# A change to a kernel

A Trainium2 kernel in raw Bass. Each change is traced through the code before it is run; then its result is given, and at the end why.

## The inputs

From the reference program:

~~~python
kernel_name = 'mk_audio_tower_d4_tok_audfeat512_r4_8f405a'
~~~

The reference program's inputs, by name, type and shape:

~~~text
x: float32 [64, 250, 24]
L0_tok_W: float32 [128, 120]
L0_tok_b: float32 [128]
L0_tok_gamma: float32 [128]
L0_tok_beta: float32 [128]
L0_attn_Lambda_re: float32 [128, 64]
L0_attn_Lambda_im: float32 [128, 64]
L0_attn_P: float32 [128, 64, 2]
L0_attn_B: float32 [128, 64, 2]
L0_attn_C: float32 [128, 64, 2]
L0_attn_D: float32 [128]
L0_attn_log_step: float32 [128]
L0_ffn_W_router: float32 [128, 32]
L0_ffn_b_router: float32 [32]
L0_ffn_W_up: float32 [8, 128, 341]
L0_ffn_b_up: float32 [8, 341]
L0_ffn_W_down: float32 [32, 341, 128]
L0_ffn_b_down: float32 [32, 128]
L1_attn_li_Win: float32 [128, 128]
L1_attn_li_Wrec: float32 [128, 128]
L1_attn_li_tau: float32 [128]
L1_attn_li_b: float32 [128]
L1_attn_li_Wout: float32 [128, 128]
L1_attn_re_Wq: float32 [128, 128]
L1_attn_re_Wk: float32 [128, 128]
L1_attn_re_Wv: float32 [128, 128]
L1_attn_re_Wo: float32 [128, 128]
L1_attn_re_bo: float32 [128]
L1_attn_re_theta: float32 [8]
L1_attn_re_gnw: float32 [128]
L1_attn_re_gnb: float32 [128]
L1_attn_la_Wq: float32 [128, 128]
L1_attn_la_bq: float32 [128]
L1_attn_la_Wk: float32 [128, 128]
L1_attn_la_bk: float32 [128]
L1_attn_la_Wv: float32 [128, 128]
L1_attn_la_bv: float32 [128]
L1_attn_la_Wo: float32 [128, 128]
L1_attn_la_bo: float32 [128]
L1_attn_rt_W1: float32 [32, 128]
L1_attn_rt_b1: float32 [32]
L1_attn_rt_W2: float32 [3, 32]
L1_attn_rt_b2: float32 [3]
L1_attn_fusion_w: float32 [3]
L1_attn_ln_w: float32 [128]
L1_attn_ln_b: float32 [128]
L1_ffn_gate_w: float32 [128, 16]
L1_ffn_w1: float32 [16, 128, 512]
L1_ffn_b1: float32 [16, 512]
L1_ffn_w2: float32 [16, 512, 128]
L1_ffn_b2: float32 [16, 128]
L1_ffn_sw1: float32 [128, 512]
L1_ffn_sb1: float32 [512]
L1_ffn_sw2: float32 [512, 128]
L1_ffn_sb2: float32 [128]
L2_attn_W_slow: float32 [2576, 128]
L2_attn_W_out: float32 [128, 512]
L2_attn_ln_gamma: float32 [128]
L2_attn_ln_beta: float32 [128]
L2_ffn_Wg: float32 [128, 8]
L2_ffn_W1: float32 [8, 128, 256]
L2_ffn_b1: float32 [8, 256]
L2_ffn_W2: float32 [8, 256, 128]
L2_ffn_b2: float32 [8, 128]
L3_attn_pos_emb: float32 [1, 511, 128]
L3_attn_Wq: float32 [128, 128]
L3_attn_bq: float32 [128]
L3_attn_Wk: float32 [128, 128]
L3_attn_bk: float32 [128]
L3_attn_Wv: float32 [128, 128]
L3_attn_bv: float32 [128]
L3_attn_Wp: float32 [128, 128]
L3_attn_bp: float32 [128]
L3_attn_Wo: float32 [128, 128]
L3_attn_bo: float32 [128]
L3_attn_pos_bias_u: float32 [8, 16]
L3_attn_pos_bias_v: float32 [8, 16]
L3_ffn_Wg: float32 [128, 16]
L3_ffn_bg: float32 [16]
L3_ffn_We: float32 [16, 128, 128]
L3_ffn_be: float32 [16, 128]
~~~

## The kernel

This version passes the check below. Parts that the changes do not touch are left out, as marked.

~~~python
import concourse.bass as bass
from concourse import mybir
from contextlib import ExitStack, contextmanager
F32 = mybir.dt.float32
BF16 = mybir.dt.bfloat16
I32 = mybir.dt.int32
U32 = mybir.dt.uint32
ALU = mybir.AluOpType
ACT = mybir.ActivationFunctionType
AX = mybir.AxisListType
B = 64
TIN = 250
DIN = 24
CTX = 5
T = TIN - CTX + 1
# ... lines 16 to 18 left out
NT = N // HT
# ... lines 20 to 26 left out
        self.eng, self.sem, self.n = eng, sem, 0
# ... lines 28 to 41 left out
    def sb(self, name, shape, dt=F32):
        return self.ctx.enter_context(self.nc.sbuf_tensor(f"{self.name}_{name}", shape, dt))
    def ps(self, name, shape, dt=F32):
        return self.ctx.enter_context(self.nc.psum_tensor(f"{self.name}_{name}", shape, dt))
    def sem(self, name):
        s = self.ctx.enter_context(self.nc.semaphore(f"{self.name}_{name}"))
        self.sems.append(s)
        return s
# ... lines 50 to 72 left out
def consts_stage(nc, st, ident):
    ready = st.sem("ident_ready")
    with st.step() as block:
        @block.gpsimd
        def _(pool):
            nc.gpsimd.memset(ident[:], 0.0).then_inc(ready, 1)
            pool.wait_ge(ready, 1)
            nc.gpsimd.affine_select(out=ident[:], in_=ident[:], compare_op=ALU.not_equal, fill=1.0,
                                    base=0, pattern=[[-1, 128]], channel_multiplier=1).then_inc(ready, 1)
# ... lines 82 to 108 left out
        s_sq = st.sem("squared")
        s_var = st.sem("var_ready")
        s_rt = st.sem("root_ready")
        V = nc.vector
# ... lines 113 to 222 left out
def ln_stage(nc, c, name, src, dst, dstT, second=None):
    NG, NB = NT // CT, 5
    with Stage(nc, name) as st:
# ... lines 226 to 238 left out
        s_x = st.sem("x_ready")
        s_tp = st.sem("transposed")
        s_cp = st.sem("xT_ready")
        if second is not None:
            gb = st.sb("gb", [HT, 2, D])
            z = [st.sb(f"z{q}", [HT, CT, D]) for q in range(2)]
            s_z = st.sem("z_ready")
            s_vz = st.sem("z_var_ready")
            s_qz = st.sem("z_root_ready")
        V = nc.vector
# ... lines 249 to 388 left out
def s4_kernel_stage(nc, c, Lre, Lim, P, Bm, C, Dv, log_step, cos, sin, dre, dim, kpad):
    with Stage(nc, "s4k") as st:
# ... lines 391 to 407 left out
        S = st.sb("S", [HT, 2, 2, SN, 8])
# ... lines 409 to 420 left out
        s_sq = st.sem("squared")
        s_sm = st.sem("sums_copied")
        s_out = st.sem("stored")
# ... lines 424 to 543 left out
        with st.step() as block:
            @block.vector
            def _(dve):
# ... lines 547 to 551 left out
                W = [x[:] for x in w]
# ... lines 553 to 590 left out
def s4_conv_stage(nc, c, kpad, H, h_out, xn, xnT):
    NG, NB = NT // CT, 3
    with Stage(nc, "s4c") as st:
        U = st.sb("U", [HT, B, 2, D])
# ... lines 595 to 612 left out
        V = nc.vector
        Uf = U[:].rearrange("p b c d -> p (b c) d")
# ... lines 615 to 697 left out
    with Stage(nc, "lnf") as st:
# ... lines 699 to 710 left out
        s_x = st.sem("x_ready")
# ... lines 712 to 714 left out
        V = nc.vector
# ... lines 716 to 781 left out
def route_stage(nc, c, name, E, cap, xnT, Wr, br, xp, idx_out, cum, ends):
# ... lines 783 to 785 left out
    G = cap // HT
# ... lines 787 to 789 left out
    with Stage(nc, name) as st:
        L = st.sb("L", [HT, TC, E, C])
# ... lines 792 to 801 left out
        before = st.sb("before", [128, 128])
# ... lines 803 to 825 left out
        s_mx = st.sem("max_taken")
        s_ex = st.sem("exp_done")
        s_pr = st.sem("probability")
        s_lg = st.sem("gates_copied")
        s_out = st.sem("stored")
# ... lines 831 to 844 left out
        V = nc.vector
# ... lines 846 to 1003 left out
    G = cap // HT
# ... lines 1005 to 1028 left out
        s_g = [st.pool_sem(f"gathered{k}") for k in range(NX)]
# ... lines 1030 to 1037 left out
        V = nc.vector
# ... lines 1039 to 1149 left out
def shared_stage(nc, c, xnT, sw1, sb1, sw2, sb2, h, h_out, F=512):
# ... lines 1151 to 1153 left out
    with Stage(nc, "shared") as st:
# ... lines 1155 to 1164 left out
        s_x = [st.sem(f"x_loaded{i}") for i in range(NB)]
        s_in = [st.sem(f"h_loaded{i}") for i in range(NB)]
        s_out = [st.sem(f"stored{i}") for i in range(NB)]
# ... lines 1168 to 1247 left out
NH = 8
# ... lines 1249 to 1260 left out
        s_out = st.sem("stored")
# ... lines 1262 to 1284 left out
        S = st.sb("S", [D, B, T])
# ... lines 1286 to 1309 left out
        s_out = st.sem("stored")
        V = nc.vector
# ... lines 1312 to 1408 left out
def mix_weights_stage(nc, c, xnT, W1, b1, W2, b2, fusion, wgt):
    R = D // 4
    with Stage(nc, "mixw") as st:
# ... lines 1412 to 1426 left out
        s_x = st.sem("ready")
        s_act = st.sem("act")
        s_out = st.sem("stored")
        V = nc.vector
        with st.step() as block:
            @block.sync
            def _(sp):
# ... lines 1434 to 1438 left out
                xv = xnT.rearrange("p (b t) -> p b t", b=B)
# ... lines 1440 to 1479 left out
    P = nc.gpsimd
# ... lines 1481 to 1483 left out
        own(P.affine_select(out=v, in_=v, compare_op=ALU.is_ge, fill=0.0, base=0, pattern=[[-HD, NH], [0, wd]], channel_multiplier=1))
        own(P.affine_select(out=v, in_=v, compare_op=ALU.is_ge, fill=0.0, base=HD - 1, pattern=[[HD, NH], [0, wd]], channel_multiplier=-1))
PARTS = (slice(0, 112), slice(112, HT))
def retention_stage(nc, c, xnT, liqT, wt, vecs, theta, wgt, h, h_out):
    G = 16
    HW_ = HD + 1
    KX = D + NH
    with Stage(nc, "ret") as st:
        WOUT, RQ, RK, RV, RO, LQ, LK, LV, LO = range(9)
# ... lines 1493 to 1510 left out
        bc = st.sb("bc", [HT, G, D])
        bt = st.sb("bt", [HT, G, D])
        QM = st.sb("QM", [D, 2, T])
        KT = st.sb("KT", [D, T])
# ... lines 1515 to 1525 left out
        mx = [st.sb(f"mx{k}", [HT, 2, NH]) for k in range(2)]
# ... lines 1527 to 1542 left out
        s_x = [st.sem(f"loaded{k}") for k in range(2)]
        s_lq = st.sem("liquid_loaded")
        s_hb = st.sem("h_loaded")
        s_g = st.sem("product_done")
        s_da = st.sem("act_read")
        s_dd = st.sem("dve_read")
        s_mx = st.sem("max_ready")
        s_ex = st.sem("exp_done")
# ... lines 1551 to 1554 left out
        s_sq = st.sem("squared")
# ... lines 1556 to 1563 left out
        s_out = st.sem("stored")
        V, P = nc.vector, nc.gpsimd
# ... lines 1566 to 1625 left out
        order = [("Q", 0), ("V", 0), ("L", 0)]
# ... lines 1627 to 1637 left out
        with nc.Fori(0, B // G) as i, st.step() as block:
# ... lines 1639 to 1654 left out
            def _(pe):
                def mm(o_, l, r, first=True, last=True):
                    return nc.tensor.matmul(o_, l, r, start=first, stop=last)
                def free(*job):
                    n = at[job]
                    if n >= 4:
                        if on_act[n - 4]:
                            pe.wait_ge(s_da, act_upto(*order[n - 4]))
                        else:
                            pe.wait_ge(s_dd, dve_upto(*order[n - 4]))
                    return ring[n % 4]
# ... lines 1666 to 1731 left out
                def outs(j):
                    p = free("O", j)
                    pe.wait_ge(s_li, j + 1)
                    pe.wait_ge(s_da, act_upto("X", j))
# ... lines 1736 to 1762 left out
            def _(dve):
                own = Chain(dve, s_own)
                full = [D, 2, T]
                def projected(j):
# ... lines 1767 to 1769 left out
                    V.tensor_copy(KT[:], p[:, 1, 0:T]).then_inc(s_dd, 1)
# ... lines 1771 to 1788 left out
                    V.tensor_tensor(sv, slot("S", j, q)[0:HT, :, 0:2 * wd].rearrange("p b (a s) -> p b a s", a=2),
                                    dm[:, f, None, None, 0:wd].to_broadcast([HT, 2, 2, wd]), ALU.mult).then_inc(s_dd, 1)
# ... lines 1791 to 1795 left out
                def maxed(j, f):
                    m = mx[j % 2][:, f, :]
                    own(V.tensor_reduce(m, sc[j % 2][f][:], AX.X, ALU.max))
                    V.tensor_scalar(m, m, -1.0, None, ALU.mult).then_inc(s_mx, 1)
# ... lines 1800 to 1813 left out
                def centred(j):
# ... lines 1815 to 1821 left out
                    V.tensor_tensor(co[:], pv[:, :, :, 0:HD], mu[:].unsqueeze(3).to_broadcast([HT, 2, NH, HD]), ALU.subtract).then_inc(s_dd, 1)
# ... lines 1823 to 1836 left out
                def fused(j):
# ... lines 1838 to 1841 left out
                    V.tensor_tensor(fu[j % 2][:], p[0:HT, 0, 0:2 * D].rearrange("p (f d) -> p f d", f=2),
                                    bc[:, j, None, :].to_broadcast([HT, 2, D]), ALU.add).then_inc(s_dd, 1)
# ... lines 1844 to 1851 left out
                def added(j):
# ... lines 1853 to 1856 left out
                    for f in range(2):
                        V.scalar_tensor_tensor(fu[j % 2][:, f, :], fu[j % 2][:, f, :], mv[j % 2][:, f, 0:1], wv[:, 0, :],
                                               ALU.subtract, ALU.mult).then_inc(s_own, 1)
# ... lines 1860 to 1865 left out
                for j in range(G + 2):
                    front, mid, tail = j < G, 1 <= j <= G, j >= 2
# ... lines 1868 to 1898 left out
            def _(pool):
# ... lines 1900 to 1904 left out
                P.tensor_tensor(bc[:], bc[:], bt[:], ALU.add).then_inc(s_bc, 1)
# ... lines 1906 to 1908 left out
            def _(act):
                def exped(j, f):
                    act.wait_ge(s_mx, 2 * j + f + 1)
# ... lines 1912 to 1914 left out
                    ins.then_inc(s_ex, 1)
# ... lines 1916 to 1925 left out
                def turned(j, q):
# ... lines 1927 to 1933 left out
                    nc.scalar.activation(dst, src, ACT.Copy).then_inc(s_da, 1)
                def squared(j):
# ... lines 1936 to 1946 left out
                def turned_out(j):
                    p = slot("X", j)
                    act.wait_ge(s_g, at["X", j] + 1)
                    for k in range(2):
                        ins = nc.scalar.activation(oT[:, k].rearrange("p f t -> p (f t)"), p[:, k, 0:T], ACT.Copy, scale=mw[:, j, 1 + k:2 + k])
                    ins.then_inc(s_da, 1)
                elu_parts(0)
                for j in range(G + 2):
# ... lines 1955 to 1959 left out
                    if 1 <= j <= G:
                        squared(j - 1)
# ... lines 1962 to 1969 left out
FH = 8
FD = 64
SL = B
PROJ = FH * (5 * FD + 2)
KW = FH * FD
def slow_weights_stage(nc, c, W, dst, Wout, dst_out):
    NR = 5 * KW // 128
    with Stage(nc, "slow") as st:
# ... lines 1978 to 1981 left out
        tp = [st.ps(f"tp{i}", [D, 4, 128]) for i in range(2)]
# ... lines 1983 to 1985 left out
        s_out = st.sem("stored")
        HR = 5 * FD + 2
        src_kind = [0, 1, 3, 2, 4]
        with st.step() as block:
            @block.sync
            def _(sp):
                for n in range(NR):
                    kind, hp = divmod(n, 4)
                    for a in range(2):
                        r = (2 * hp + a) * HR + src_kind[kind] * FD
                        sp.dma_start(w[a * FD:(a + 1) * FD, n, :], W[r:r + FD, :]).then_inc(s_in, 16)
                for hd in range(FH):
                    r = hd * HR + 5 * FD
                    sp.dma_start(w[2 * hd:2 * hd + 2, NR, :], W[r:r + 2, :]).then_inc(s_in, 16)
                sp.dma_start(wo[:], Wout.rearrange("o (c k) -> o c k", c=4)).then_inc(s_in, 16)
                sp.wait_ge(s_cp, NR + 5)
                sp.dma_start(dst[:, 0:5 * KW], wt[:, 0:NR, :].rearrange("p n k -> p (n k)")).then_inc(s_out, 16)
                sp.dma_start(dst[:, 5 * KW:PROJ], wt[:, NR, 0:2 * FH]).then_inc(s_out, 16)
# ... lines 2004 to 2006 left out
            def _(pe):
                pe.wait_ge(s_in, 16 * (2 * NR + FH + 1))
                for n in range(NR + 5):
# ... lines 2010 to 2013 left out
                    elif n == NR:
                        ins = nc.tensor.transpose(tp[n % 2][:, 0, 0:2 * FH], w[0:2 * FH, n, :], c.ident[0:2 * FH, 0:2 * FH])
                    else:
                        ins = nc.tensor.transpose(tp[n % 2][:, 0, :], wo[:, n - NR - 1, :], c.ident[:])
                    ins.then_inc(s_tp, 1)
            @block.vector
            def _(dve):
                for n in range(NR + 5):
                    dve.wait_ge(s_tp, n + 1)
                    if n < NR:
                        ins = nc.vector.tensor_copy(wt[:, n, :], tp[n % 2][:, 0, :])
                    elif n == NR:
                        ins = nc.vector.tensor_copy(wt[:, n, 0:2 * FH], tp[n % 2][:, 0, 0:2 * FH])
                    else:
                        ins = nc.vector.tensor_copy(wot[:, n - NR - 1, :], tp[n % 2][:, 0, :])
                    ins.then_inc(s_cp, 1)
def delta_stage(nc, c, xT, wslow, kr, ur, zz):
    with Stage(nc, "delta") as st:
        X = st.sb("X", [D, SL, T])
        W = st.sb("W", [D, PROJ])
        xc = st.sb("xc", [D, 2, SL])
        QK = st.sb("QK", [128, 5, KW])
        sb_ = st.sb("sb", [128, FH, 2])
        mx = st.sb("mx", [128, 3 * FH])
        sm = st.sb("sm", [128, 3 * FH])
        KT = st.sb("KT", [128, 12, 128])
        maskL = st.sb("maskL", [128, 128])
# ... lines 2041 to 2057 stand in the diff
        s_g = st.sem("product_done")
        s_e = st.sem("product_copied")
        s_m = st.sem("product_masked")
        s_be = st.sem("beta_ready")
        s_mx = st.sem("max_ready")
        s_sh = st.sem("shifted")
        s_ex = st.sem("exp_done")
# ... lines 2065 to 2233 stand in the diff
                                r = slice((1 + kk) * FH, (2 + kk) * FH)
                                V.tensor_tensor(sm[:, r], sm[:, r], sb_[:, :, kk], ALU.mult).then_inc(s_own, 1)
                            own.n += 2
                            dve.wait_ge(s_own, own.n)
                            V.tensor_copy(sm[:, 0:1], sm[:, 0:1]).then_inc(s_sm, 1)
# ... lines 2239 to 2270 stand in the diff
                xv = xT.rearrange("p (b t) -> p b t", b=B)
                for k in range(8):
                    sp.dma_start(X[:, 8 * k:8 * k + 8, :], xv[:, 8 * k:8 * k + 8, :]).then_inc(s_w, 16)
                sp.dma_start(W[:], wslow[:, :]).then_inc(s_w, 16)
                sp.wait_ge(s_w, 16 * 9)
            @block.gpsimd
            def _(pool):
                own = Chain(pool, s_own)
                own(nc.gpsimd.memset(maskZ[:], 1.0))
                own(nc.gpsimd.memset(maskZ[0:64, 64:128], 0.0))
                own(nc.gpsimd.memset(maskZ[64:128, 0:64], 0.0))
                own(nc.gpsimd.affine_select(out=maskU[:], in_=maskZ[:], compare_op=ALU.is_gt, fill=0.0, base=0,
                                            pattern=[[1, 128]], channel_multiplier=-1))
                own(nc.gpsimd.affine_select(out=maskL[:], in_=maskZ[:], compare_op=ALU.is_gt, fill=0.0, base=0,
                                            pattern=[[-1, 128]], channel_multiplier=1))
                own(nc.gpsimd.affine_select(out=maskZ[:], in_=maskZ[:], compare_op=ALU.is_ge, fill=0.0, base=0,
                                            pattern=[[1, 128]], channel_multiplier=-1))
# ... lines 2288 to 2300 stand in the diff
    GROUPS = ((0, 62), (62, 61))
    TG = 62
    CP = 2 * TG
    WQ = 16 * 34
    with Stage(nc, "recur") as st:
        K = [st.sb(f"K{a}", [CP, SL, FD]) for a in range(2)]
        U = [st.sb(f"U{a}", [128, TG, FD]) for a in range(2)]
        Hh = [st.sb(f"H{a}", [CP, SL, FD]) for a in range(2)]
        pr = [st.sb(f"pr{a}", [CP, SL, FD]) for a in range(2)]
        W = [st.sb(f"W{a}", [128, 4 * WQ]) for a in range(2)]
        par = st.sb("par", [128, 2])
        e = [st.sb(f"e{a}", [CP, FD]) for a in range(2)]
        w = [st.sb(f"w{a}", [CP, SL, 2]) for a in range(2)]
        dot = [st.sb(f"dot{a}", [CP, SL]) for a in range(2)]
        mx = [st.sb(f"mx{a}", [CP, 1]) for a in range(2)]
        rs = [st.sb(f"rs{a}", [CP, 1]) for a in range(2)]
        ri = [st.sb(f"ri{a}", [CP, 1]) for a in range(2)]
        wT = [st.ps(f"wT{a}", [128, 512]) for a in range(2)]
        acc = [st.ps(f"acc{a}", [128, 512]) for a in range(2)]
        s_in = [st.sem(f"loaded{k}") for k in range(NL)]
        s_own = [st.sem(f"own{a}") for a in range(2)]
        s_dot = [st.sem(f"dots{a}") for a in range(2)]
        s_tr = [st.sem(f"turned{a}") for a in range(2)]
        s_dg = [st.sem(f"spread{a}") for a in range(2)]
        s_sum = [st.sem(f"summed{a}") for a in range(2)]
        s_mx = [st.sem(f"max{a}") for a in range(2)]
        s_ex = [st.sem(f"exp{a}") for a in range(2)]
        s_out = st.sem("stored")
        V = nc.vector
        with st.step() as block:
            @block.vector
            def _(dve):
                for a in range(2):
                    V.memset(W[a][:], 0.0).then_inc(s_own[0], 1)
                V.tensor_reduce(par[:], c.ident[:].rearrange("p (s h) -> p h s", h=2), AX.X, ALU.add).then_inc(s_own[0], 1)
                dve.wait_ge(s_own[0], 3)
        with nc.Fori(0, FH // 2) as i, nc.Fori(0, 2) as half, st.step() as block:
            @block.sync
            def _(sp):
                chains = lambda t, a: t[i, bass.ds(half * HT + GROUPS[a][0], GROUPS[a][1])].rearrange("t h s d -> (t h) s d")
                for k in range(NL):
                    r = slice(k * SC, (k + 1) * SC)
                    for a, (t0, tg) in enumerate(GROUPS):
                        for p in (slice(0, 112), slice(112, 2 * tg)):
                            sp.dma_start(K[a][p, r, :], chains(kr, a)[p, r, :]).then_inc(s_in[k], 16)
                            sp.dma_start(Hh[a][p, r, :], chains(zz, a)[p, r, :]).then_inc(s_in[k], 16)
                        sp.dma_start(U[a][2 * SC * k:2 * SC * (k + 1), 0:tg, :],
                                     ur[i].rearrange("s h t d -> (s h) t d")[2 * SC * k:2 * SC * (k + 1), bass.ds(half * HT + t0, tg), :]).then_inc(s_in[k], 16)
                for k in range(NL):
                    r = slice(k * SC, (k + 1) * SC)
                    for a, (t0, tg) in enumerate(GROUPS):
                        sp.wait_ge(s_mx[a], (k + 1) * SC)
                        for p in (slice(0, 112), slice(112, 2 * tg)):
                            sp.dma_start(hs[i].rearrange("s t h d -> (t h) s d")[bass.ds(half * (2 * HT) + 2 * t0 + p.start, p.stop - p.start), r, :],
# ... lines 2355 to 2357 left out
            def _(act):
                def spread(a, t):
                    n, tg = t + 1, GROUPS[a][1]
                    act.wait_ge(s_tr[a], n)
                    nc.scalar.activation(W[a][0:2 * n, 0:34 * TG].rearrange("p (m x) -> p m x", x=34)[:, 0:tg, 0:2],
                                         wT[a][0:2 * n, 0:2 * tg].rearrange("p (m h) -> p m h", h=2), ACT.Copy).then_inc(s_dg[a], 1)
                def exped(a, t):
                    cp = 2 * GROUPS[a][1]
                    act.wait_ge(s_mx[a], t + 1)
                    nc.scalar.activation(e[a][0:cp], Hh[a][0:cp, t, :], ACT.Exp, bias=mx[a][0:cp, 0:1],
                                         accum_out=rs[a][0:cp, 0:1]).then_inc(s_ex[a], 1)
# ... lines 2369 to 2376 left out
            def _(pe):
                for t in range(SL):
                    n = t + 1
                    for a, (t0, tg) in enumerate(GROUPS):
# ... lines 2381 to 2387 left out
                        for j in range(16):
                            for q in range(4):
                                m = 16 * q + j
                                if m < tg:
                                    ins = nc.tensor.matmul(acc[a][32 * q:32 * q + 32, 0:FD], W[a][0:2 * n, WQ * q + 32 * j:WQ * q + 32 * j + 32],
                                                           U[a][0:2 * n, m, :], start=(j == 0), stop=(j == 15 or m + 1 == tg))
                        ins.then_inc(s_sum[a], 1)
            @block.vector
            def _(dve):
                own = [Chain(dve, s_own[a]) for a in range(2)]
                def dots(a, t):
                    n, cp = t + 1, 2 * GROUPS[a][1]
                    if t:
                        dve.wait_ge(s_ex[a], t)
                    V.tensor_tensor(pr[a][0:cp, 0:n, :], K[a][0:cp, 0:n, :], e[a][0:cp, None, :].to_broadcast([cp, n, FD]), ALU.mult).then_inc(s_own[a], 1)
# ... lines 2403 to 2410 left out
                def finish(a, t):
# ... lines 2412 to 2414 left out
                    V.tensor_reduce(mx[a][0:cp], Hh[a][0:cp, t, :], AX.X, ALU.max, negate=True).then_inc(s_mx[a], 1)
# ... lines 2416 to 2427 left out
def delta_out_stage(nc, c, hs, wout, xn, h, h_out):
    NG, NB = B // 2, 3
    EDGE = (slice(0, 112), slice(112, HT))
    with Stage(nc, "dout") as st:
# ... lines 2432 to 2441 left out
        s_out = [st.sem(f"stored{q}") for q in range(NB)]
# ... lines 2443 to 2454 left out
        with st.step() as block:
# ... lines 2456 to 2502 left out
            def _(act):
                for n in range(4 * NG):
# ... lines 2505 to 2507 left out
                    nc.scalar.activation(tT[n % 2][:], tp[n % 4][:, :, 0:HT], ACT.Copy).then_inc(s_cp, 1)
# ... lines 2509 to 2525 left out
def choice_stage(nc, c, xn, xnT, Wg, W1, b1, W2, b2, h, h_out):
    NQ, NB = NT // CT, 4
    NP, NL = B // 2, 3
    EDGE = (slice(0, 112), slice(112, HT))
    with Stage(nc, "choice") as st:
        L = st.sb("L", [HT, 2, B, CE])
# ... lines 2532 to 2549 left out
        P = [st.sb(f"P{i}", [HT, 2, 2, CE, CS]) for i in range(2)]
# ... lines 2551 to 2555 left out
        gp = [st.ps(f"gp{i}", [128, 512]) for i in range(2)]
# ... lines 2557 to 2562 left out
        s_x = [st.sem(f"x_loaded{i}") for i in range(NL)]
        s_h = [st.sem(f"h_loaded{i}") for i in range(NL)]
        s_out = [st.sem(f"stored{i}") for i in range(NL)]
# ... lines 2566 to 2569 left out
        s_mx = st.sem("max_taken")
        s_ex = st.sem("exp_done")
# ... lines 2572 to 2577 left out
        s_g = st.sem("gathered")
# ... lines 2579 to 2587 left out
        V = nc.vector
        with st.step() as block:
            @block.sync
            def _(sp):
# ... lines 2592 to 2597 left out
                for k in range(2):
# ... lines 2599 to 2601 left out
                    sp.dma_start(bd[k * CS:(k + 1) * CS, :, :], bass.AP(b2.tensor, k * D, [[0, CS], [2 * D, CE // 2], [1, D]])).then_inc(s_we, 16)
# ... lines 2603 to 2685 left out
        with st.step() as block:
# ... lines 2687 to 2705 left out
            def _(pe):
# ... lines 2707 to 2758 left out
                for i in range(NP):
                    more = i + 1 < NP
# ... lines 2761 to 2833 left out
RP = 2 * T - 1
WB = T + HT - 1
def position_stage(nc, c, pos, Wp, bp, pT):
    with Stage(nc, "pos") as st:
# ... lines 2838 to 2846 left out
        s_x = st.sem("ready")
        s_out = st.sem("stored")
# ... lines 2849 to 2872 left out
def relative_stage(nc, c, xnT, pT, Wq, bq, Wk, bk, Wv, bv, Wo, bo, pu, pv_, scr, h, h_out):
    SCALE = HD ** -0.5
    G = 8
# ... lines 2876 to 2878 left out
    with Stage(nc, "rel") as st:
# ... lines 2880 to 2888 left out
        xc = st.sb("xc", [D, G, T])
# ... lines 2890 to 2892 left out
        KT = st.sb("KT", [D, T])
# ... lines 2894 to 2897 left out
        mx = [st.sb(f"mx{k}", [HT, 2, NH]) for k in range(2)]
# ... lines 2899 to 2907 left out
        s_g = st.sem("product_done")
# ... lines 2909 to 2913 left out
        s_mx = st.sem("max_ready")
        s_ex = st.sem("exp_done")
        s_hx = st.sem("h_biased")
        s_out = st.sem("stored")
        V = nc.vector
# ... lines 2919 to 2955 left out
        def step_of(new, cur):
# ... lines 2957 to 2959 left out
            order = proj(0)
# ... lines 2961 to 2975 left out
            with st.step() as block:
# ... lines 2977 to 3012 left out
                def _(pe):
                    def mm(o_, l, r, first=True, last=True):
                        return nc.tensor.matmul(o_, l, r, start=first, stop=last)
                    def free(*job):
                        n = at[job]
                        if n >= 4:
                            if on_act[n - 4]:
                                pe.wait_ge(s_da, act_upto(*order[n - 4]))
                            else:
                                pe.wait_ge(s_dd, dve_upto(*order[n - 4]))
                        return ring[n % 4]
# ... lines 3024 to 3124 left out
                            V.tensor_tensor(Vp[j % 2][:], slot("V", j)[0:HT, 0, 0:2 * D].rearrange("p (f d) -> p f d", f=2).unsqueeze(2).to_broadcast(four),
                                            mk[:, None, :, :].to_broadcast(four), ALU.mult).then_inc(s_dd, 1)
# ... lines 3127 to 3132 left out
                        V.tensor_tensor(sv, sv, slot("S", j, q)[0:HT, :, 0:2 * T], ALU.add).then_inc(s_dd, 1)
# ... lines 3134 to 3208 left out
def last_stage(nc, c, Wg, bg, We, be, h, out):
# ... lines 3210 to 3213 left out
    with Stage(nc, "last") as st:
# ... lines 3215 to 3224 left out
        be_ = st.sb("be", [E, D])
# ... lines 3226 to 3244 left out
        s_x = st.sem("x_ready")
# ... lines 3246 to 3248 left out
        s_z = st.sem("gate_ready")
        s_act = st.sem("exp_done")
        s_hx = st.sem("choice_wide")
        s_g = [st.pool_sem(f"gathered{k}") for k in range(8)]
        s_dn = st.sem("expert_done")
        s_y = st.sem("y_ready")
        s_out = st.sem("stored")
        V = nc.vector
# ... lines 3257 to 3407 left out
def build_audio_tower(nc, a, out):
    scratch = lambda name, *shape, dt=F32: nc.dram_tensor(name, list(shape), dt).ap()
# ... lines 3410 to 3416 left out
    kr, zz = (scratch(n, FH // 2, T, 2, SL, FD) for n in ("kr", "zz"))
    ur, hs = scratch("ur", FH // 2, SL, 2, T, FD), scratch("hs", FH // 2, SL, T, 2, FD)
    pT, scr = scratch("pT", D, RP + 1), scratch("scr", 2 * B, HT, NH, WB)
    of = lambda layer: (lambda *names: [a[f"{layer}_{n}"] for n in names])
    with Stage(nc, "const") as st:
# ... lines 3422 to 3426 left out
        with Stage(nc, "front") as st:
# ... lines 3428 to 3430 left out
            cum, ends = scratch("cum", 32 * NT, HT), scratch("ends", 32 * NT)
# ... lines 3432 to 3483 left out
~~~

## The check

Each version is built for the chip and then run in the instruction-level simulator with its race detector on. The run must end, and the outputs must be finite and agree with the reference within bounds. A version can fail by a data race, a semaphore race, a deadlock, NaN or inf, wrong values, a read of memory that it has not written, or a refusal by the build. The simulator fills memory that was never written with NaN and refuses most reads of bytes that still belong to an earlier tile. The race detector takes semaphore waits and drains, with what follows from them, as order. Queue order serves between TensorE's matmuls and transposes, except in the row-tile case below; on another engine it does not order a compute instruction's write after an earlier compute instruction's read, whatever the distance. It also counts as data races, when nothing orders them, two engines on one PSUM bank and 32-partition quadrant, reads included; two matmuls from different row tiles of one tiling mode into one bank and quadrant; and two Pool instructions in which different Q7 cores both read or both write the same 16 partitions, the cores being counted from each operand's start partition. A wait on an engine's compute instruction covers its earlier compute instructions. Most reads of SBUF or PSUM bytes last written under another tensor's name are refused, padding included.

## Change 1, to the kernel above

~~~diff
--- before.py
+++ after.py
@@ -2041,17 +2041,17 @@
         maskU = st.sb("maskU", [128, 128])
         maskZ = st.sb("maskZ", [128, 128])
         half_mask = [st.sb(f"hm{what}", [128, FD]) for what in "ULZ"]
-        lvl = [(st.sb(f"B{k}{g}{p}", [128, 4, 2, FD]), st.sb(f"U{k}{g}{p}", [128, 4, FD]))
-               for p in range(2) for k in range(2) for g in range(2)]
-        first = lambda k, g: lvl[2 * k + g]
-        later = lambda k, l: lvl[4 + 2 * k + l % 2]
+        first = [[st.sb(f"B{k}{g}", [128, 4, 3, FD]) for g in range(2)] for k in range(2)]
+        later = [[st.sb(f"B{k}l{x}", [128, 4, 3, FD]) for x in range(3)] for k in range(2)]
+        level = lambda k, g, l: first[k][g] if l == 0 else later[k][(1, 0, 1, 2)[l - 1]]
         P = [st.sb(f"P{k}", [128, 4, FD]) for k in range(2)]
-        az = [st.sb(f"az{g}", [128, 4, FD]) for g in range(2)]
+        az = [[st.sb(f"az{q}{g}", [128, 4, FD]) for g in range(2)] for q in range(2)]
         Uf = st.sb("Uf", [128, 4, 2, FD])
         Z = st.sb("Z", [128, 4, 2, FD])
         gp = [st.ps(f"gp{i}", [128, 512]) for i in range(2)]
-        pR = [[st.ps(f"pR{k}{p}", [128, 8, FD]) for p in range(2)] for k in range(2)]
-        pS = [st.ps(f"pS{k}", [128, 4, 2, FD]) for k in range(2)]
+        pT = [st.ps(f"pT{k}", [128, 8, FD]) for k in range(2)]
+        pM = [st.ps(f"pM{k}", [128, 4, 2, FD]) for k in range(2)]
+        pS = [st.ps(f"pS{k}", [128, 8, FD]) for k in range(2)]
         s_w = st.sem("weights")
         s_own = st.sem("own")
         s_x = st.sem("x_ready")
@@ -2065,169 +2065,231 @@
         s_sm = st.sem("scale_ready")
         s_k = st.sem("keys_ready")
         s_v = st.sem("values_ready")
-        s_R = [st.sem(f"applied{k}") for k in range(2)]
-        s_S = [st.sem(f"squared{k}") for k in range(2)]
+        s_S = [st.sem(f"squared_applied{k}") for k in range(2)]
+        s_T = [st.sem(f"tail{k}") for k in range(2)]
+        s_dt = [st.sem(f"tail_read{k}") for k in range(2)]
         s_dv = [st.sem(f"applied_read{k}") for k in range(2)]
         s_ac = [st.sem(f"squared_read{k}") for k in range(2)]
         s_z = st.sem("z_read")
         s_out = st.sem("stored")
         s_out2 = st.sem("keys_stored")
         V = nc.vector
-        SQ = 4
-        LV = SQ + 3
-        slots = [(g, l, k) for g in range(2) for l in range(LV) for k in range(2)]
+        SQ, TL = 4, 3
         HALF = [slice(0, 64), slice(64, 128)]
+        NH_, NM, NG_, NE, NV = 2 * SQ, 10, 15, 9, 4
         PROJ_AT = {0: 0, 1: 1, 2: 2, 3: 3, 4: 4, 5: 5}
         TURN_AT = {16: 0, 17: 1, 18: 2}
         GRAM_AT = {19: 0, 20: 1, 21: 2, 22: 3, 23: 4, 24: 5}
         PROJ_READ = {s + 1: j for s, j in PROJ_AT.items()}
         TURN_READ = {s + 1: j for s, j in TURN_AT.items()}
         MASK_AT = {s + 1: j for s, j in GRAM_AT.items() if j < 5}
-        MASK_AT[len(slots) - 1] = 5
+        MASK_AT[27] = 5
         MAX_AT, EXP_AT, SUM_AT = 5, 9, 12
         VAL_AT = {7: (0, 0), 8: (1, 0), 16: (0, 1), 17: (1, 1)}
-        def step_of(new, old, done):
+        MASKED = [2, 4, 5, 7, 9, 10]
+        def entries(pairs):
+            order = []
+            for G in range(2 * pairs):
+                for x in range(SQ):
+                    for k in range(2):
+                        order.append((G // 2, 14 * (G % 2) + len(order) % 14, ("head", G, x, k)))
+                        if x < TL:
+                            order.append((G // 2, 14 * (G % 2) + len(order) % 14, ("tail", G - 1, x, k) if G else None))
+            for x in range(TL):
+                for k in range(2):
+                    order.append((pairs, 28, ("tail", 2 * pairs - 1, x, k)))
+            return order
+        def step_of(base, solves, preps):
+            work = entries(solves) if solves else [(0, n, None) for n in range(28)]
             with st.step() as block:
-                solve, prep = old is not None, new is not None
                 @block.tensor
                 def _(pe):
                     def mm(o, l, r):
                         return nc.tensor.matmul(o, l, r, start=True, stop=True)
-                    def free(n):
+                    def head(G, l, k):
+                        j, g = divmod(G, 2)
+                        now = level(k, g, l)
+                        if l == 0 and j:
+                            pe.wait_ge(s_m, NM * (j - 1) + MASKED[3 * g + k])
+                            pe.wait_ge(s_v, NV * (j - 1) + 2 * g + k + 1)
+                        if SQ * G + l:
+                            pe.wait_ge(s_ac[k], SQ * G + l)
+                            pe.wait_ge(s_dv[k], SQ * G + l)
+                        more = slice(1, 3) if l < SQ - 1 else slice(2, 3)
+                        for a in range(4):
+                            for h in HALF:
+                                mm(pM[k][h, a, more.start - 1:2, :], now[h, a, 0, :], now[h, a, more, :])
+                            for x, h in enumerate(HALF):
+                                ins = mm(pS[k][HALF[1 - x], a, :], now[h, a, 1, :], now[h, a, 0, :])
+                        ins.then_inc(s_S[k], 1)
+                    def tail(G, m, k):
+                        now = level(k, G % 2, SQ)
+                        if m == 0:
+                            pe.wait_ge(s_ac[k], SQ * (G + 1))
+                            pe.wait_ge(s_dv[k], SQ * (G + 1))
+                            if G and k == 0:
+                                pe.wait_ge(s_z, G)
+                        if TL * G + m:
+                            pe.wait_ge(s_dt[k], TL * G + m)
+                        for a in range(4):
+                            for h in HALF:
+                                ins = mm(pT[k][h, a, :], now[h, a, 0, :], P[k][h, a, :] if m else now[h, a, 2, :])
+                        ins.then_inc(s_T[k], 1)
+                    def outer(G):
+                        j, g = divmod(G, 2)
+                        if j:
+                            pe.wait_ge(s_m, NM * (j - 1) + MASKED[3 * g + 2])
+                        pe.wait_ge(s_dt[0], TL * (G + 1))
+                        for a in range(4):
+                            for h in HALF:
+                                ins = mm(pT[0][h, a, :], az[j % 2][g][h, a, :], P[0][h, a, :])
+                        ins.then_inc(s_T[0], 1)
+                    def free(p, n):
                         if n >= 11:
-                            pe.wait_ge(s_m, [2, 4, 5, 7, 9, 10][n - 11])
+                            pe.wait_ge(s_m, NM * p + MASKED[n - 11])
                         elif n >= 2:
-                            pe.wait_ge(s_e, n - 1)
+                            pe.wait_ge(s_e, NE * p + n - 1)
+                        elif p:
+                            pe.wait_ge(s_m, NM * p)
                     xv = xc[:].rearrange("p a s -> p (a s)")
                     kt = lambda kind, hd: KT[FD * (hd % 2):FD * (hd % 2) + FD, 4 * kind + hd // 2, :]
-                    for n, (g, l, k) in enumerate(slots):
-                        if solve:
-                            now, u = first(k, g) if l == 0 else later(k, min(l, SQ))
-                            if g or l:
-                                pe.wait_ge(s_ac[k], SQ * g + min(l, SQ))
-                            if l < SQ:
-                                for a in range(4):
-                                    for h in HALF:
-                                        ins = mm(pS[k][h, a, 0, :], now[h, a, 1, :], now[h, a, 0, :])
-                                        if l < SQ - 1:
-                                            ins = mm(pS[k][h, a, 1, :], now[h, a, 0, :], now[h, a, 1, :])
-                                ins.then_inc(s_S[k], 1)
-                            if g or l:
-                                pe.wait_ge(s_dv[k], LV * g + l)
-                            if g and l == 0 and k == 0:
-                                pe.wait_ge(s_z, 1)
-                            for a in range(4):
-                                for h in HALF:
-                                    ins = mm(pR[k][l % 2][h, a, :], now[h, a, 0, :], (u if l <= SQ else P[k])[h, a, :])
-                            ins.then_inc(s_R[k], 1)
-                            if l == LV - 1 and k == 1:
-                                pe.wait_ge(s_dv[0], LV * (g + 1))
-                                for a in range(4):
-                                    for h in HALF:
-                                        ins = mm(pR[0][LV % 2][h, a, :], az[g][h, a, :], P[0][h, a, :])
-                                ins.then_inc(s_R[0], 1)
-                        if not prep:
+                    for p, n, job in work:
+                        if job is not None:
+                            kind, G, x, k = job
+                            (head if kind == "head" else tail)(G, x, k)
+                            if kind == "head" and x == SQ - 1 and k == 0 and G:
+                                outer(G - 1)
+                            if n == 28 and x == TL - 1 and k == 1:
+                                outer(G)
+                        if p >= preps:
                             continue
                         if n in PROJ_AT:
                             j = PROJ_AT[n]
-                            free(j)
+                            free(p, j)
+                            b = (NG_ * p + j) % 2
                             if j == 0:
-                                pe.wait_ge(s_x, 1)
-                                mm(gp[0][:, 0:2 * FH], xv, W[:, 5 * KW:PROJ]).then_inc(s_g, 1)
+                                pe.wait_ge(s_x, p + 1)
+                                mm(gp[b][:, 0:2 * FH], xv, W[:, 5 * KW:PROJ]).then_inc(s_g, 1)
                             else:
-                                mm(gp[j % 2][:], xv, W[:, (j - 1) * KW:j * KW]).then_inc(s_g, 1)
+                                mm(gp[b][:], xv, W[:, (j - 1) * KW:j * KW]).then_inc(s_g, 1)
                         if n in TURN_AT:
                             j = TURN_AT[n]
-                            free(6 + j)
+                            free(p, 6 + j)
                             if j == 0:
-                                pe.wait_ge(s_k, 1)
+                                pe.wait_ge(s_k, p + 1)
                             for m in range(4):
-                                ins = nc.tensor.transpose(gp[j % 2][:, m * 128:(m + 1) * 128],
+                                ins = nc.tensor.transpose(gp[(NG_ * p + 6 + j) % 2][:, m * 128:(m + 1) * 128],
                                                           QK[:, j, m * 128:(m + 1) * 128], c.ident[:])
                             ins.then_inc(s_g, 1)
                         if n in GRAM_AT:
                             j = GRAM_AT[n]
-                            free(9 + j)
+                            free(p, 9 + j)
                             if j == 0:
-                                pe.wait_ge(s_e, 9)
+                                pe.wait_ge(s_e, NE * p + 9)
                             g, kind = divmod(j, 3)
                             for a in range(4):
                                 hd = 2 * a + g
                                 for h in HALF:
-                                    ins = mm(gp[(9 + j) % 2][h, a * FD:(a + 1) * FD], kt((1, 2, 1)[kind], hd)[:, h], kt((1, 2, 0)[kind], hd)[:, h])
+                                    ins = mm(gp[(NG_ * p + 9 + j) % 2][h, a * FD:(a + 1) * FD], kt((1, 2, 1)[kind], hd)[:, h], kt((1, 2, 0)[kind], hd)[:, h])
                             ins.then_inc(s_g, 1)
                 @block.scalar
                 def _(act):
-                    for n, (g, l, k) in enumerate(slots):
-                        if solve and l < SQ:
-                            act.wait_ge(s_S[k], SQ * g + l + 1)
-                            m = 2 if l < SQ - 1 else 1
-                            nc.scalar.activation(later(k, l + 1)[0][:, :, 0:m, :], pS[k][:, :, 0:m, :], ACT.Copy).then_inc(s_ac[k], 1)
-                        if not prep:
+                    for p, n, job in work:
+                        if job is not None and job[0] == "head":
+                            kind, G, l, k = job
+                            act.wait_ge(s_S[k], SQ * G + l + 1)
+                            new = level(k, G % 2, l + 1)
+                            for x, h in enumerate(HALF):
+                                ins = nc.scalar.activation(new[h, :, 0, :], pS[k][HALF[1 - x], 0:4, :], ACT.Copy)
+                            if l < SQ - 1:
+                                ins = nc.scalar.activation(new[:, :, 1, :], pM[k][:, :, 0, :], ACT.Copy)
+                            ins.then_inc(s_ac[k], 1)
+                        if p >= preps:
                             continue
                         if n in PROJ_READ:
                             j = PROJ_READ[n]
-                            act.wait_ge(s_g, j + 1)
+                            b = (NG_ * p + j) % 2
+                            act.wait_ge(s_g, NG_ * p + j + 1)
                             if j == 0:
-                                nc.scalar.activation(sb_[:].rearrange("p h a -> p (h a)"), gp[0][:, 0:2 * FH],
+                                if p:
+                                    act.wait_ge(s_v, NV * p)
+                                    act.wait_ge(s_out2, 64 * p)
+                                nc.scalar.activation(sb_[:].rearrange("p h a -> p (h a)"), gp[b][:, 0:2 * FH],
                                                      ACT.Sigmoid).then_inc(s_e, 1)
                             else:
-                                nc.scalar.activation(QK[:, j - 1, :], gp[j % 2][:], ACT.Copy).then_inc(s_e, 1)
+                                nc.scalar.activation(QK[:, j - 1, :], gp[b][:], ACT.Copy).then_inc(s_e, 1)
                             if j == 5:
                                 nc.scalar.activation(sb_[:], sb_[:], ACT.Sqrt).then_inc(s_be, 1)
                         if n == EXP_AT:
-                            act.wait_ge(s_sh, 1)
+                            act.wait_ge(s_sh, p + 1)
                             nc.scalar.activation(QK[:, 0:3, :], QK[:, 0:3, :], ACT.Exp).then_inc(s_ex, 1)
                         if n in TURN_READ:
                             j = TURN_READ[n]
-                            act.wait_ge(s_g, 7 + j)
-                            nc.scalar.activation(KT[:, 4 * j:4 * j + 4, :], gp[j % 2][:].rearrange("p (a s) -> p a s", a=4),
+                            act.wait_ge(s_g, NG_ * p + 7 + j)
+                            nc.scalar.activation(KT[:, 4 * j:4 * j + 4, :], gp[(NG_ * p + 6 + j) % 2][:].rearrange("p (a s) -> p a s", a=4),
                                                  ACT.Copy).then_inc(s_e, 1)
                 qk = QK[:, 0:3, :].rearrange("p k (h d) -> p (k h) d", d=FD)
                 wide_of = lambda t: t[:].unsqueeze(2).to_broadcast([128, 3 * FH, FD])
                 @block.gpsimd
                 def _(pool):
-                    if not prep:
-                        return
-                    pool.wait_ge(s_mx, 1)
-                    nc.gpsimd.tensor_tensor(qk, qk, wide_of(mx), ALU.subtract).then_inc(s_sh, 1)
-                    pool.wait_ge(s_sm, 1)
-                    nc.gpsimd.tensor_tensor(qk, qk, wide_of(sm), ALU.mult).then_inc(s_k, 1)
+                    for p in range(preps):
+                        pool.wait_ge(s_mx, p + 1)
+                        nc.gpsimd.tensor_tensor(qk, qk, wide_of(mx), ALU.subtract).then_inc(s_sh, 1)
+                        pool.wait_ge(s_sm, p + 1)
+                        nc.gpsimd.tensor_tensor(qk, qk, wide_of(sm), ALU.mult).then_inc(s_k, 1)
                 @block.vector
                 def _(dve):
                     own = Chain(dve, s_own)
-                    if prep:
-                        V.tensor_copy(xc[:].rearrange("p a s -> p s a"), X[:, :, bass.ds(2 * new, 2)]).then_inc(s_x, 1)
-                    for n, (g, l, k) in enumerate(slots):
-                        if solve:
-                            u = (first(k, g) if l == 0 else later(k, min(l, SQ)))[1]
-                            dve.wait_ge(s_R[k], (LV + 1 - k) * g + l + 1)
-                            if l < SQ:
-                                V.tensor_tensor(later(k, l + 1)[1][:], u[:], pR[k][l % 2][:, 0:4, :],
-                                                ALU.subtract if l == 0 else ALU.add).then_inc(s_dv[k], 1)
-                            else:
-                                if k and l == LV - 1 and g == 0 and done is not None:
-                                    dve.wait_ge(s_out, 128)
-                                o = Uf[:, :, g, :] if k and l == LV - 1 else P[k][:]
-                                V.tensor_tensor(o, u[:], pR[k][l % 2][:, 0:4, :], ALU.add).then_inc(s_dv[k], 1)
-                            if l == LV - 1 and k == 1:
-                                dve.wait_ge(s_R[0], (LV + 1) * (g + 1))
-                                V.tensor_copy(Z[:, :, g, :], pR[0][LV % 2][:, 0:4, :]).then_inc(s_z, 1)
-                        if not prep:
+                    def read_head(G, l, k):
+                        u = level(k, G % 2, l)[:, :, 2, :]
+                        dve.wait_ge(s_S[k], SQ * G + l + 1)
+                        if l == SQ - 1 and G:
+                            dve.wait_ge(s_dt[k], TL * G)
+                        if SQ * G + l:
+                            dve.wait_ge(s_dv[k], SQ * G + l)
+                        V.tensor_tensor(level(k, G % 2, l + 1)[:, :, 2, :], u, pM[k][:, :, 1, :], ALU.subtract if l == 0 else ALU.add).then_inc(s_dv[k], 1)
+                    def read_tail(G, m, k):
+                        j, g = divmod(G, 2)
+                        u = level(k, g, SQ)[:, :, 2, :]
+                        dve.wait_ge(s_T[k], (TL + 1 - k) * G + m + 1)
+                        ends = k and m == TL - 1
+                        if ends and j:
+                            dve.wait_ge(s_out, 128 * j)
+                        o = Uf[:, :, g, :] if ends else P[k][:]
+                        V.tensor_tensor(o, u, pT[k][:, 0:4, :], ALU.add).then_inc(s_dt[k], 1)
+                    def read_outer(G):
+                        dve.wait_ge(s_T[0], (TL + 1) * (G + 1))
+                        if G >= 2:
+                            dve.wait_ge(s_out, 128 * (G // 2))
+                        V.tensor_copy(Z[:, :, G % 2, :], pT[0][:, 0:4, :]).then_inc(s_z, 1)
+                    for p, n, job in work:
+                        if n == 0 and p < preps:
+                            V.tensor_copy(xc[:].rearrange("p a s -> p s a"), X[:, :, bass.ds(2 * (base + p), 2)] if solves == 0 else
+                                          X[:, :, bass.ds(2 * (base + p) + 2, 2)]).then_inc(s_x, 1)
+                        if job is not None:
+                            kind, G, x, k = job
+                            (read_head if kind == "head" else read_tail)(G, x, k)
+                            if kind == "head" and x == SQ - 1 and k == 1 and G:
+                                read_outer(G - 1)
+                            if n == 28 and x == TL - 1 and k == 1:
+                                read_outer(G)
+                        if p >= preps:
                             continue
                         if n == MAX_AT:
-                            dve.wait_ge(s_e, 4)
+                            dve.wait_ge(s_e, NE * p + 4)
                             V.tensor_reduce(mx[:], qk, AX.X, ALU.max).then_inc(s_mx, 1)
                         if n in VAL_AT:
                             vk, vg = VAL_AT[n]
-                            dve.wait_ge(s_e, 6)
-                            dve.wait_ge(s_be, 1)
+                            dve.wait_ge(s_e, NE * p + 6)
+                            dve.wait_ge(s_be, p + 1)
+                            if solves:
+                                dve.wait_ge(s_dv[vk], SQ * (2 * p + vg) + 1)
                             vv = QK[:, 3 + vk, :].rearrange("p (a g d) -> p g a d", a=4, g=2)[:, vg]
                             be = sb_[:, :, vk].rearrange("p (a g) -> p g a", g=2)[:, vg].unsqueeze(2)
-                            V.tensor_tensor(first(vk, vg)[1][:], vv, be.to_broadcast([128, 4, FD]),
+                            V.tensor_tensor(level(vk, vg, 0)[:, :, 2, :], vv, be.to_broadcast([128, 4, FD]),
                                             ALU.mult).then_inc(s_v, 1)
                         if n == SUM_AT:
-                            dve.wait_ge(s_ex, 1)
+                            dve.wait_ge(s_ex, p + 1)
                             own(V.tensor_reduce(sm[:], qk, AX.X, ALU.add))
                             own(V.reciprocal(sm[:], sm[:]))
                             for kk in range(2):
@@ -2239,32 +2301,40 @@
                         if n in MASK_AT:
                             j = MASK_AT[n]
                             gg, kind = divmod(j, 3)
-                            dve.wait_ge(s_g, 10 + j)
-                            G = gp[(9 + j) % 2][:, 0:4 * FD].rearrange("p (a s) -> p a s", a=4)
+                            dve.wait_ge(s_g, NG_ * p + 10 + j)
+                            G = gp[(NG_ * p + 9 + j) % 2][:, 0:4 * FD].rearrange("p (a s) -> p a s", a=4)
                             bc = lambda m: half_mask[m][:, None, :].to_broadcast([128, 4, FD])
                             if kind < 2:
                                 for m in range(2):
-                                    V.tensor_tensor(first(kind, gg)[0][:, :, m, :], G, bc(m), ALU.mult).then_inc(s_m, 1)
+                                    V.tensor_tensor(level(kind, gg, 0)[:, :, m, :], G, bc(m), ALU.mult).then_inc(s_m, 1)
                             else:
-                                V.tensor_tensor(az[gg][:], G, bc(2), ALU.mult).then_inc(s_m, 1)
+                                V.tensor_tensor(az[(p + (solves > 0)) % 2][gg][:], G, bc(2), ALU.mult).then_inc(s_m, 1)
                 @block.sync
                 def _(sp):
                     by_chain = lambda t, j, h: t.rearrange("f (n a) g s d -> n a s f g d", a=2)[j, h]
                     by_step = lambda t, j, h: t.rearrange("f s g (n a) d -> n a s f g d", a=2)[j, h]
-                    if done is not None:
+                    def results(j):
+                        sp.wait_ge(s_z, 2 * j + 2)
                         for h in range(2):
                             for g in range(2):
-                                sp.dma_start(by_step(ur, done, h)[:, :, g], Uf[HALF[h], :, g, :]).then_inc(s_out, 16)
-                                sp.dma_start(by_chain(zz, done, h)[:, :, g], Z[HALF[h], :, g, :]).then_inc(s_out, 16)
-                    if prep:
-                        sp.wait_ge(s_k, 1)
+                                sp.dma_start(by_step(ur, base + j, h)[:, :, g], Uf[HALF[h], :, g, :]).then_inc(s_out, 16)
+                                sp.dma_start(by_chain(zz, base + j, h)[:, :, g], Z[HALF[h], :, g, :]).then_inc(s_out, 16)
+                    def keys(p):
+                        sp.wait_ge(s_k, p + 1)
                         for h in range(2):
                             for g in range(2):
-                                sp.dma_start(by_chain(kr, new, h)[:, :, g],
+                                sp.dma_start(by_chain(kr, base + p + (solves > 0), h)[:, :, g],
                                              QK[HALF[h], 2, :].rearrange("p (a g d) -> p a g d", a=4, g=2)[:, :, g]).then_inc(s_out2, 16)
-                        sp.wait_ge(s_out2, 64)
-                    if done is not None:
-                        sp.wait_ge(s_out, 128)
+                    for p in range(max(solves, preps)):
+                        if p:
+                            results(p - 1)
+                        if p < preps:
+                            keys(p)
+                    if solves:
+                        results(solves - 1)
+                        sp.wait_ge(s_out, 128 * solves)
+                    if preps:
+                        sp.wait_ge(s_out2, 64 * preps)
         with st.step() as block:
             @block.sync
             def _(sp):
@@ -2288,13 +2358,11 @@
                 for m, full in enumerate((maskU, maskL, maskZ)):
                     for h in HALF:
                         own(nc.gpsimd.tensor_copy(half_mask[m][h, :], full[h, h]))
-        NP = T // 2
-        step_of(0, None, None)
-        step_of(1, 0, None)
-        with nc.Fori(0, NP - 2) as i:
-            step_of(i + 2, i + 1, i)
-        step_of(None, NP - 1, NP - 2)
-        step_of(None, None, NP - 1)
+        NP, US_ = T // 2, 6
+        step_of(0, 0, 1)
+        with nc.Fori(0, NP // US_) as i:
+            step_of(US_ * i, US_, US_)
+        step_of(NP // US_ * US_, NP % US_, NP % US_ - 1)
 def recur_stage(nc, c, kr, ur, zz, hs):
     SC = 16
     NL = SL // SC
~~~

### Trace

1. The diff, hunk by hunk.
- Buffers: `lvl` pairs become `first` (4) and `later` (6) tiles of [128,4,3,64]. `az` is doubled. PSUM `pR`/`pS` become `pT[2]`, `pM[2]`, `pS[2]`.
- Semaphores: `s_R` goes; `s_T` and `s_dt` arrive. `s_S` now signals the squaring and the apply together.
- Schedule: `entries` interleaves the head of group G with the tail of G-1. A step can now carry several preps and solves, with counters scaled by NM, NG_, NE and NV.
- PE: `head` writes `pM`, `pS`; `tail` and `outer` write `pT`; `gp` banks follow `NG_*p`.
- ACT: copies `pS` across halves and `pM` slot 0 into the next level; the prep waits are scaled.
- DVE: `read_head`, `read_tail`, `read_outer`; values and masks go into the three-slot tiles.
- SP: `results`, `keys`. The driver is one prep, 20 loop trips of six, then 3 solves and 2 preps.

2. PSUM space. `gp` takes 2 banks. `pT` and `pS` are 8*64*4 = 2048 bytes, one bank each, so 4 banks. `pM` is 4*2*64*4 = 2048 bytes, one bank each, so 2. The total is 8 of 8 banks. SBUF grows by 6144 bytes for the levels (30720 against 24576) plus 2048 for `az`. X at 62976, W at 10304, QK at 10240 and the rest stay near 135 KB, far below the limit.

3. Matmul legality and row tiles. In `head`, `mm(pS[k][HALF[1 - x], a, :], now[h, a, 1, :], now[h, a, 0, :])` sends row half 0 to partitions 64-127 and row half 1 to 0-63. `pM[k][h, ...]` keeps row half h on output half h. Is any bank and quadrant written by both row tiles? In `pS[k]` the lower output half is fed only by rows 64-127, and the upper only by rows 0-63. `pM[k]` is also one to one, and `pT[k]` likewise. No row-tile conflict arises. Each product is a single `start=True` matmul, so clearing the written-bits destroys no partial sum.

4. Arithmetic. For l=0..2, `more` is 1:3, giving output 0:2: slot 0 is B0ᵀB1 and slot 1 is B0ᵀu. For l=3 it is 2:3, giving output 1:2, B0ᵀu only. `pS` is B1ᵀB0. These are the products of the old form. The ACT copies `new[h, :, 0, :]` from `pS[k][HALF[1 - x], 0:4, :]`, which undoes the crossed halves. Tail m=0 uses u4 and m=1,2 use P, as before.

5. Level reuse. Levels 1,2,3,4 are `later` 1,0,1,2. Level 4 of G-1 lives through its tail. Head (G,3,k) rewrites it: the DVE waits `s_dt[k] >= TL * G`, meaning all three tail reads. The ACT write of slot 0 waits only for `s_S[k] = 4G+4`. Could the PE still be reading slot 0 for tail (G-1,2,k)? That tail is issued before head (G,3,k), and MATMULs complete in program order, so `s_S` covers it. Level 3 over level 1 is covered by `s_S` of l=2 and by `dve.wait_ge(s_dv[k], SQ * G + l)`.

6. Banks before rewriting. Head (G,l,k) waits for both `s_ac[k]` and `s_dv[k]` at SQ*G+l, so both readers of `pM[k]` and the reader of `pS[k]` have finished. For k=0, `s_T` counts 4 per group: tails of group 0 give 1,2,3, outer gives 4, and tail (1,0,0) gives 5; the DVE waits `4*1+0+1 = 5`. For k=1 it counts 3. The counts agree.

7. Readers against each other. After head (0,0,0) increments `s_S[0]` to 1, the ACT runs:
`act.wait_ge(s_S[k], SQ * G + l + 1)`, two copies from `pS[0]`, then `nc.scalar.activation(new[:, :, 1, :], pM[k][:, :, 0, :], ACT.Copy)`.
The DVE runs `dve.wait_ge(s_S[k], SQ * G + l + 1)`, and at G=0, l=0 no other wait, then `V.tensor_tensor(..., u, pM[k][:, :, 1, :], ...)`.
Are these in one bank? `pM[0]` is exactly one 2 KiB bank, and slots 0 and 1 interleave inside it on all 128 partitions. Both engines therefore read all four quadrants of one bank.

8. Does anything order the two reads? `read_head` waits on `s_S`, `s_dt` and `s_dv`, never on `s_ac`. The ACT never waits on `s_dv` in its head code. The ACT's two `pS` copies ahead merely delay it, which is no wait. The PE's joint wait on `s_ac` and `s_dv` comes after both reads and orders only the next head. The Trainium skill's PSUM page says ScalarE-read with VectorE-read on one bank and quadrant raises the collision even at disjoint columns. Both reads depend on the same value 1 of `s_S[0]`, with no edge between them. At a middle trip, G=3, l=1, k=1, both wait for `s_S[1] >= 14`; the DVE adds `s_dv[1] >= 13`, its own count. The pair is again unordered. At l=3 the ACT skips `pM`, so the fault is at l=0,1,2 only.

9. Earlier failure? `step_of(0, 0, 1)` has no solve jobs and reads only `gp`. `free` waits for `s_e` or `s_m` before each bank is reused: for j=2 it waits `s_e >= 1`, for gram n=11 `s_m >= 2`, and for n=14 `s_m >= 7`. The 15 `gp` uses are 6+3+6. Its masks and values fill all three slots of `first` before the first solve, and `az[0]` is filled for `az[j % 2]` at j=0. Nothing there fails.

10. Deadlock. Solve j=0 starts with no wait. VAL at n=16 for k=0 needs `s_dv[0] >= 4*(2p+1)+1`; the DVE handles head (2p+1,0,0) at n=14. For k=1 it is n=16 against VAL at 17. The DVE end of tail G=2j needs `s_out >= 128*j`; SP issues `results(j-1)` after `s_z >= 2j`, met by outer (2j-1), which the DVE reads earlier. `keys(p)` follows `results(p-1)` and precedes `results(p)`, so no cycle closes.

11. Driver range. NP = 123. The loop solves 0..119 and preps 1..120; the last step solves 120..122 and preps 121,122. `az[(p + 1) % 2]` at p=5 writes `az[0]`, which the next trip's j=0 reads. Indices hold.

12. Weighing. Space, arithmetic, counts and level reuse close. The merge of the squaring and apply products into `pM` leaves ACT and DVE reading one bank unordered, from the first solve onward, on every schedule as far as ordering goes. The forecast is a PSUM bank conflict reported as a data race between the ACT copy of `pM[k][:, :, 0, :]` and the DVE read of `pM[k][:, :, 1, :]`.

Verdict before the run: it fails with a data race (chance of passing: 4 in 100).

### Result

The version failed with a data race.

~~~text
PsumBankConflict: PSUM bank conflict (core 0): Activation READ(delta_pM0) and the earlier DVE READ(delta_pM0) both use PSUM bank 4, partitions 0-31, and nothing orders them: the earlier instruction is DVE instruction #7378 and engine Activation is only synchronized with DVE instructions through #7376.
Prior Instruction I-31074 : DVE TensorTensor wait:S[delta_squared_applied0]>=1 out=[dt.float32@delta_B0l1_set+128:[[768, 128], [192, 4], [1, 64]]] in=[dt.float32@delta_B00_set+128:[[768, 128], [192, 4], [1, 64]], dt.float32@delta_pM0_set+64:[[512, 128], [128, 4], [1, 64]]] op=AluOpType.subtract  update:S[delta_applied_read0]++1
Current Instruction I-30541 : ACT Activation out=[dt.float32@delta_B0l1_set+64:[[768, 128], [192, 4], [1, 64]]] in=[dt.float32@delta_pM0_set:[[512, 128], [128, 4], [1, 64]], 0, 1, 0] func=ActivationFunctionType.Copy  update:S[delta_squared_read0]++1
~~~

## Trying a fix

Steps 7 and 8 found it. DVE #7378 (I-31074) reads `pM0` slot 1 at offset 64; Activation (I-30541) reads slot 0 of that tensor, in PSUM bank 4, and is synchronized only through DVE #7376. `read_head` needs a wait for the ACT copy, `s_ac[k]`, at levels 0 to 2.

~~~diff
--- before.py
+++ after.py
@@ -2244,4 +2244,6 @@
                         u = level(k, G % 2, l)[:, :, 2, :]
                         dve.wait_ge(s_S[k], SQ * G + l + 1)
+                        if l < SQ - 1:
+                            dve.wait_ge(s_ac[k], SQ * G + l + 1)
                         if l == SQ - 1 and G:
                             dve.wait_ge(s_dt[k], TL * G)
~~~

Count SQ*G+l+1 of `s_ac[k]` comes from the ACT copy of `pM` at that level, so the DVE read follows it for both k. The next ACT increment needs a head that waits for `s_dv[k]`, so none races with the new wait. ACT reaches each head needing only earlier DVE work, so no cycle closes. No space or increment count changes. The remaining risk is a fault elsewhere in the long schedule that the early stop hid. Chance of passing: 88 in 100.

The patched version passed the check.

The run confirms that ordering the two `pM` readers is enough for the simulator; the patched version was not run on a chip. The wait cures the fault at levels 0 to 2 and keeps the merged bank. It gives up the overlap of the DVE apply with ACT's two `pS` copies, because `s_ac[k]` rises only after the last copy. Copying `pM` first, with a semaphore of its own, would be another place to mend.

## Why change 1 failed

The rule is in the check's text and on the Trainium skill's PSUM page: two engines on one bank and quadrant collide, reads included. Before the change, ACT alone read `pS` and DVE alone read `pR`, each in its own bank. A chip would be harmed where the reads overlap: the page measured error status 1004 and mostly wrong data for ScalarE-read against VectorE-read (this kernel not run on a chip).

The trace in hindsight. The forecast was right, and step 8 decided it. The message confirms the pair of step 7, and its bank number fits the sizes in step 2 laid out in the order of the declarations (`gp` 0-1, `pT` 2-3, `pM` from 4). The patched version adds only the DVE wait and passes, which settles in the simulator, for the version with that wait, the doubts closed in steps 5, 6, 10 and 11 about level reuse, the `s_T` counts, the result stores and the driver range. Step 8 rested on printed lines; that the counts start from zero in each trip rests on `st.step()`, whose definition is left out.

To carry over. When a change merges products into one PSUM bank, list every engine that reads that bank and check that a semaphore wait or a drain, or what follows from them, orders each pair of readers on different engines that share a 32-partition quadrant of it, even at disjoint columns. A shared wait on the producing matmul orders neither reader against the other.
